# A change to a kernel

A Trainium2 kernel in raw Bass. Each change is traced through the code before it is run; then its result is given, and at the end why.

## The kernel

This version passes the check below. Parts that the changes do not touch are left out, as marked.

~~~python
from contextlib import ExitStack
import numpy as np
import concourse.bass as bass
from concourse import mybir
P = 128
F32 = mybir.dt.float32
BF16 = mybir.dt.bfloat16
ALU = mybir.AluOpType
ACT = mybir.ActivationFunctionType
AX = mybir.AxisListType.X
NB, T, D = 16, 256, 128
NTOK = NB * T
# ... lines 13 to 18 left out
C_ID, C_MEAN, C_TRI, C_COS, C_SIN = 0, 128, 256, 384, 640
# ... lines 20 to 37 left out
    up, lo = np.array([2.0 ** 36, 2.0 ** -17, 0.0]), np.array([0.0, -2.0 ** -16, -2.0 ** 37])
# ... lines 39 to 54 left out
        self.nc, self.ctx, self.ins = nc, ctx, ins
# ... lines 56 to 59 left out
        self.XT = self.sb("XT", [P, NTOK])
        self.HT = self.sb("HT", [P, NTOK])
        self.CST = self.sb("CST", [P, C_END])
        self.MOD = self.sb("MOD", [P, 4, 6, NB])
# ... lines 64 to 66 left out
        self.bank = [ctx.enter_context(nc.psum_tensor(f"bank{i}", [P, 512], F32)) for i in range(8)]
        self.ID = self.CST[:, C_ID:C_ID + P]
        self.MEAN = self.CST[:, C_MEAN:C_MEAN + P]
    def sb(self, name, shape, dt=F32, ctx=None):
        return (ctx or self.ctx).enter_context(self.nc.sbuf_tensor(name, shape, dt))
    def sem(self, name):
        if name not in self.sems:
            self.sems[name] = self.ctx.enter_context(self.nc.semaphore(name))
        return self.sems[name]
def start_phase(c, x_in):
    nc, b = c.nc, c.bank
    G = 4
# ... lines 79 to 85 left out
        XS = c.sb("XS", [P, NG, G, D], ctx=ctx)
# ... lines 87 to 89 left out
        x_turned, x_copied = c.sem("x_turned"), c.sem("x_copied")
        xv = x_in.rearrange("b (g p) d -> p (b g) d", p=P)
        block = ctx.enter_context(nc.Block())
        @block.sync
        def _(sp):
            sp.dma_start(c.CST[:, :], c.ins["consts"]).then_inc(const_in, 16)
            for g in range(NG):
                sp.dma_start(XS[:, g, :, :], xv[:, g * G:(g + 1) * G, :]).then_inc(x_landed[g], 16)
        @block.scalar
        def _(act):
            for l in range(4):
                act.dma_start(CT[:, l, :], c.ins[f"cT{l}"]).then_inc(mod_in, 16)
                act.dma_start(WM[:, l, :], c.ins[f"wmod{l}"]).then_inc(mod_in, 16)
            act.wait_ge(mod_in, 16 * 8)
            nc.scalar.activation(SC[:, :, :], CT[:, :, :], ACT.Silu).then_inc(silu_ready, 1)
        @block.gpsimd
        def _(pool):
            nc.gpsimd.memset(c.HALF[:, :], -0.5).then_inc(const_ready, 1)
            nc.gpsimd.memset(c.ONES[:, :], 1.0).then_inc(const_ready, 1)
        @block.tensor
        def _(pe):
            pe.wait_ge(const_in, 16)
            for g in range(NG):
                pe.wait_ge(x_landed[g], 16)
                if g >= 2:
                    pe.wait_ge(x_copied, g - 1)
                for k in range(G):
                    m = pe.transpose(b[g % 2][:, k * P:(k + 1) * P], XS[:, g, k, :], c.ID)
                m.then_inc(x_turned, 1)
            pe.wait_ge(silu_ready, 1)
            for l in range(4):
                for j in range(6):
                    m = pe.matmul(b[2][:, (l * 6 + j) * NB:(l * 6 + j + 1) * NB],
                                  WM[:, l, j * D:(j + 1) * D], SC[:, l, :], start=True, stop=True)
            m.then_inc(mod_mm, 1)
# ... lines 125 to 146 left out
    G = 4
# ... lines 148 to 150 left out
        XS = c.sb("XO", [P, NG, G, D], ctx=ctx)
        o_turned, o_copied, o_out = c.sem("o_turned"), c.sem("o_copied"), c.sem("o_out")
        block = ctx.enter_context(nc.Block())
        @block.tensor
        def _(pe):
            for g in range(NG):
                if g >= 2:
                    pe.wait_ge(o_copied, g - 1)
                for k in range(G):
                    t = g * G + k
                    m = pe.transpose(b[g % 2][:, k * P:(k + 1) * P], c.XT[:, t * P:(t + 1) * P], c.ID)
                m.then_inc(o_turned, 1)
        @block.vector
        def _(v):
            for g in range(NG):
                v.wait_ge(o_turned, g + 1)
                v.tensor_copy(XS[:, g, :, :].rearrange("p k d -> p (k d)"), b[g % 2][:, :]).then_inc(o_copied, 1)
        @block.sync
        def _(sp):
            for g in range(NG):
                sp.wait_ge(o_copied, g + 1)
                sp.dma_start(ov[:, g * G:(g + 1) * G, :], XS[:, g, :, :]).then_inc(o_out, 16)
            sp.wait_ge(o_out, 16 * NG)
class Signal:
    def __init__(self, sem):
        self.sem, self.base, self.per = sem, 0, 1
    def value(self, b, k=None):
        return b * self.per + (self.base + (self.per if k is None else k))
def after(eng, signal, b, k=None):
    value = signal.value(b, k)
    if not isinstance(value, int) or value > 0:
        eng.wait_ge(signal.sem, value)
def signals(c, **per):
    found = []
    for name, n in per.items():
        s = c.free.pop() if c.free else Signal(c.sem(name))
        s.per = n
        found.append(s)
    return found
def close(c, found, n=NB):
    for s in found:
        s.base += n * s.per
    c.free.extend(reversed(found))
def attention_phase(c, cfg):
    nc, bank = c.nc, c.bank
# ... lines 196 to 206 left out
    NS = NU // PK
    SV = HV if PK == 1 or HV == 16 else 2 * HV
    KROWS = P if causal else FREE
    R2 = cfg["CW"] // P
# ... lines 211 to 221 left out
        sb = lambda name, shape, dt=F32: c.sb(cfg["name"] + name, shape, dt, ctx)
# ... lines 223 to 255 left out
            LS, LE, NLAM = sb("LS", [P, 2, 16]), sb("LE", [P, 2, 16]), sb("NLAM", [P, 16])
            CSQ = sb("CSQ", [P, 2, 16, VW])
            CM, CR = sb("CM", [P, 2, 16]), sb("CR", [P, 2, 16])
        w_in, zeroed, vx_ones, sg_ready, sgm_ready, gate_mm, gate_ready, ls_ready, le_ready, lam_ready = (
            c.sem(cfg["name"][0:2] + n) if n in ("w_in", "zeroed", "vx_ones") else c.sem(n)
            for n in ("w_in", "zeroed", "vx_ones", "sg_ready", "sgm_ready", "gate_mm", "gate_ready",
                      "ls_ready", "le_ready", "lam_ready"))
        rows_in, rows_ready = c.sem(cfg["name"][0:2] + "rows_in"), c.sem(cfg["name"][0:2] + "rows_ready")
        S = signals(c, mean_ready=int(centered), xc_ready=int(centered), sq_ready=1, var_ready=1, ve_ready=1, rs_ready=1, dg_ready=1, bc_ready=1,
                    xn_ready=1, h_ready=1, qk_ready=QK, qk_copied=QK, half_ready=int(bool(rope)), rope_ready=int(bool(rope)),
                    hi_ready=R, res_ready=R, mid_ready=R, lo_ready=R, high_sent=32, mid_sent=32, parts_sent=16 * 10, high_sent_1=32 * (R - 1), mid_sent_1=32 * (R - 1), parts_sent_1=16 * 8 * (R - 1),
                    v_ready=1, v_copied=1, s_ready=NH, s_used=NH, nmq_ready=4 * int(causal), mt_ready=2, mhi_ready=2, mlo_ready=2, go=2,
                    st_ready=NH, p_ready=NH, pv_done=NU, ct_ready=NS, t_ready=NS, rc_ready=NS, cx_ready=NS,
                    dif_ready=2 * NS * DF, csq_ready=DF, cm_ready=2 * DF, cr_ready=DF, cxn_ready=DF,
# ... lines 270 to 296 left out
        tok = lambda b: slice(b * T, (b + 1) * T) if isinstance(b, int) else bass.ds(b * T, T)
        one = lambda b: slice(b, b + 1) if isinstance(b, int) else bass.ds(b, 1)
# ... lines 299 to 333 left out
        block = ctx.enter_context(nc.Block())
# ... lines 335 to 794 left out
def tok(b, n=T):
    return slice(b * n, (b + 1) * n) if isinstance(b, int) else bass.ds(b * n, n)
def one(b):
    return slice(b, b + 1) if isinstance(b, int) else bass.ds(b, 1)
def norm_phase(c, cfg, NT, LG=None, prefetch=()):
    nc, bank, SRC, centered = c.nc, c.bank, cfg["nsrc"], cfg["ncentered"]
    E = cfg.get("E", 0) if LG is not None else 0
    with ExitStack() as ctx:
        sb = lambda name, shape, dt=F32: c.sb(cfg["name"] + "n" + name, shape, dt, ctx)
# ... lines 804 to 807 left out
        S = signals(c, n_mean=int(centered), n_xc=int(centered), n_sq=1, n_var=1, n_ve=1, n_rs=1, n_dg=1, n_bc=1, n_xn=1,
                    n_h=1, n_copied=1, n_logits=int(E > 0), n_lg=int(E > 0))
        mean, xc, sq, var, ve, rs, dg, bc, xn, hr, copied, logits, lg = S
        w_in = c.sem(cfg["name"] + "n_w_in")
# ... lines 812 to 822 left out
        block = ctx.enter_context(nc.Block())
        @block.sync
        def _(sp):
            for dst, src in loads:
                sp.dma_start(dst, c.ins[src]).then_inc(w_in, 16)
            for dst, src, sem in prefetch:
                sp.dma_start(dst, c.ins[src]).then_inc(sem, 16)
# ... lines 830 to 868 left out
        def _(pool):
            def step(t, m):
                if has(-1, t):
                    d = (m - 1) % 2
                    after(pool, ve, t - 1)
                    after(pool, dg, t - 3)
                    nc.gpsimd.tensor_tensor(RS[:, d, :], VE[:, d, :], c.HALF[:, 0:2], ALU.pow).then_inc(rs.sem, 1)
            steps(pool, step)
        @block.scalar
        def _(act):
            def step(t, m):
                if has(0, t):
                    if centered:
                        after(act, xc, t)
                    after(act, var, t - 2)
                    nc.scalar.activation(SQ[:, m % 2, :], XC[:, m, :] if centered else SRC[:, tok(t)], ACT.Square).then_inc(sq.sem, 1)
                if has(-4, t):
                    after(act, hr, t - 4)
                    nc.scalar.copy(NT[:, tok(t - 4)], H[:, m % 4, :]).then_inc(copied.sem, 1)
            steps(act, step)
# ... lines 889 to 933 left out
NT_TILES = NTOK // P
def combine_phase(c, cfg, LG, CB3, CBF):
    nc, bank, E, name = c.nc, c.bank, cfg["E"], cfg["name"]
    N = NT_TILES
    G = 8
    with ExitStack() as ctx:
        sb = lambda nm, shape, dt=F32: c.sb(name + "c" + nm, shape, dt, ctx)
        PB, W = sb("PB", [P, N, E]), sb("W", [P, N, E])
        R1, R2, R3, R4 = (sb(f"R{k}", [P, N]) for k in range(4))
        GG = G if E == 64 else E
        KEY = sb("KEY", [P, N, GG])
        RK, SELG, CMP = sb("RK", [P, N, GG]), sb("SELG", [P, N, GG]), sb("CMP", [P, N, GG, GG])
# ... lines 946 to 949 left out
        if E == 64:
# ... lines 951 to 953 left out
            RUN = sb("RUN", [P, N, E])
# ... lines 955 to 958 left out
        block = ctx.enter_context(nc.Block())
        bc3 = lambda a, n: a.unsqueeze(2).to_broadcast([P, N, n])
        loads = [(BIAS[:, :], "rbias")] if E == 64 else []
        @block.sync
        def _(sp):
            for dst, src in loads:
                sp.dma_start(dst, c.ins[src]).then_inc(r_in, 16)
        @block.gpsimd
        def _(pool):
            nc.gpsimd.memset(CB3[:, :, :], 0.0).then_inc(r_z, 1)
# ... lines 969 to 1013 left out
        def _(v):
            count = [b0["step"]]
            def then(ins):
                count[0] += 1
                ins.then_inc(r_step, 1)
                v.wait_ge(r_step, count[0])
# ... lines 1020 to 1071 left out
            else:
# ... lines 1073 to 1079 left out
                if cfg["renorm"]:
# ... lines 1081 to 1083 left out
                    v.tensor_tensor(W[:, :, :], PB[:, :, :], bc3(R4[:, :], E), ALU.mult).then_inc(r_val, 1)
                else:
                    v.tensor_tensor(W[:, :, :], KEY[:, :, :], SELG[:, :, :], ALU.mult).then_inc(r_val, 1)
            c.counts["step"] = count[0]
            v.wait_ge(r_z, b0["z"] + 1)
            for k in range(NK + 1):
# ... lines 1090 to 1096 left out
                if k >= 1:
                    pl, t = piece(k - 1)
                    v.wait_ge(r_tm, b0["tm"] + k)
                    v.tensor_tensor(CB3[64:64 + EP, pl, t], TR[0:EP, k % 2, :], TM[0:EP, k % 2, :], ALU.subtract).then_inc(r_lo, 1)
# ... lines 1101 to 1104 left out
def experts_phase(c, cfg, NT, W1, W3, W2, CB3, CBF, w_in, nw):
    nc, bank, name = c.nc, c.bank, cfg["name"]
    NCH, sel, glu, fn = cfg["NCH"], cfg["sel"], cfg["glu"], cfg["fn"]
    F = 512
    NI = NTOK // F
    new = [s is not None and (m == 0 or sel[m - 1] != s) for m, s in enumerate(sel)]
    NBC = sum(new)
    kth = [sum(new[:m + 1]) - 1 for m in range(NCH)]
    gated = [s is not None for s in sel]
    NGT = sum(gated)
# ... lines 1115 to 1118 left out
    with ExitStack() as ctx:
        sb = lambda nm, shape, dt=F32: c.sb(name + "e" + nm, shape, dt, ctx)
        SG, HS, T1 = sb("SG", [P, 2, F]), sb("HS", [P, 4, F]), sb("T1", [P, F])
        SELB = sb("SELB", [P, max(NBC, 1), P], BF16)
        COL, FB, BPJ, TMP = sb("COL", [P, 1]), sb("FB", [P, NCH]), sb("BPJ", [8, P]), sb("TMP", [P, T])
# ... lines 1124 to 1129 left out
        S = signals(c, e_g=NCH, e_u=NCH * int(glu), e_act=NCH, e_bc=NBC, e_t1=NCH * int(glu), e_hs=NGT, e_dn=NCH,
# ... lines 1131 to 1137 left out
        def steps(eng, step):
            for i in range(2):
                step(i, i)
            with eng.Fori(0, (NI - 2) // 2) as k:
                for j in range(2):
                    step(k * 2 + (2 + j), j)
        block = ctx.enter_context(nc.Block())
        @block.sync
        def _(sp):
            for dst, src in small:
                sp.dma_start(dst, c.ins[src]).then_inc(s_in, 16)
        @block.gpsimd
# ... lines 1150 to 1155 stand in the diff
            pe.wait_ge(s_in, 16 * len(small))
            if NBC:
                pe.wait_ge(sel_in, 16)
            def up(i, j, m):
                q = (j * NCH + m) % 2
                x = NT[:, tok(i, F)]
                after(pe, act_done, i, m - 1)
                pe.matmul(bank[q][:, :], W1[:, m * P:(m + 1) * P], x, start=True, stop=True).then_inc(g_ready.sem, 1)
                if glu:
                    after(pe, t1_ready, i, m - 1)
# ... lines 1166 to 1175 left out
            def down(i, j, m):
# ... lines 1177 to 1184 left out
                if m == NCH - 1 and CBF is not None:
                    pe.matmul(bank[6 + j][:, :], BPJ[:, :], CBF[:, tok(i, F)], start=False, stop=True).then_inc(y_ready.sem, 1)
# ... lines 1187 to 1197 left out
        def _(act):
            act.wait_ge(s_in, 16 * len(small))
            def step(i, j):
                for m in range(NCH):
                    q = (j * NCH + m) % 2
                    after(act, g_ready, i, m + 1)
                    if glu:
                        after(act, t1_ready, i, m - 1)
                    elif gated[m]:
                        after(act, hs_ready, i - 1 if m == 0 else i, gi[(m - 1) % NCH])
                    if not gated[m]:
                        slot_used(act, i, m)
                    dst = HS[:, m % 4, :] if not gated[m] else SG[:, q, :]
                    nc.scalar.activation(dst, bank[q][:, :], fn, bias=FB[:, m:m + 1] if cfg.get("hbias") else 0.0)\
                        .then_inc(act_done.sem, 1)
            steps(act, step)
        @block.vector
        def _(v):
            v.wait_ge(s_in, 16 * len(small))
            def finish(i, j):
                after(v, y_ready if CBF is not None else dn_done, i)
                for n in range(2):
# ... lines 1220 to 1222 left out
                    if cfg.get("ybias") or cfg.get("plus"):
                        after(v, y_used, i, n)
                        if cfg.get("plus"):
                            v.scalar_tensor_tensor(TMP[:, :], y, COL[:, 0:1], c.HT[:, tok(b)], ALU.add, ALU.add).then_inc(y_tmp.sem, 1)
# ... lines 1227 to 1252 left out
def linear_attention_phase(c, NT):
    nc, bank = c.nc, c.bank
    N = NT_TILES
    with ExitStack() as ctx:
        sb = lambda nm, shape, dt=F32: c.sb("l" + nm, shape, dt, ctx)
        WQKV, BIAS, WO, BO = sb("WQKV", [P, 384]), sb("BIAS", [1, 384]), sb("WO", [P, P]), sb("BO", [P, 1])
        X, V, RL, EX, FQK = sb("X", [P, 2, P]), sb("V", [P, 2, P]), sb("RL", [P, 256]), sb("EX", [P, 256]), sb("F", [P, 2, 256])
# ... lines 1260 to 1262 left out
        w_in = c.sem("l_w_in")
        S = signals(c, l_x=1, l_p=1, l_v=1, l_rl=1, l_ex=1, l_f=1, l_m1=1, l_kv=1, l_ks=1, l_m2=1, l_num=1,
# ... lines 1265 to 1276 left out
        block = ctx.enter_context(nc.Block())
        @block.sync
        def _(sp):
            for dst, src in loads:
                sp.dma_start(dst, c.ins[src]).then_inc(w_in, 16)
# ... lines 1282 to 1321 left out
        def _(pool):
            def step(t, p):
                if has(1, t):
                    b, j = t + 1, 1 - p
                    fk = FQK[:, j, P:2 * P].rearrange("p (h d) -> p d h", d=8).unsqueeze(2).to_broadcast([P, 8, 8, 16])
                    vv = V[:, j, :].rearrange("p (h e) -> p e h", e=8).unsqueeze(1).to_broadcast([P, 8, 8, 16])
                    after(pool, vr, b)
                    after(pool, fr, b)
                    after(pool, kv, b - 2)
                    nc.gpsimd.tensor_tensor(M1[:, j, :, :, :], fk, vv, ALU.mult).then_inc(m1.sem, 1)
            steps(pool, step)
# ... lines 1333 to 1378 left out
def ffn(c, cfg):
    with ExitStack() as ctx:
        sb = lambda nm, shape, dt=F32: c.sb(cfg["name"] + nm, shape, dt, ctx)
        NCH, E = cfg["NCH"], cfg.get("E")
        NT = sb("NT", [P, NTOK])
        W1, W2 = sb("W1", [P, NCH * P]), sb("W2", [P, NCH, P])
        W3 = sb("W3", [P, NCH * P]) if cfg["glu"] else None
        w_in = c.sem(cfg["name"] + "w_in")
# ... lines 1387 to 1390 left out
        CBF = sb("CBF", [8, NTOK]) if cfg.get("ebias") else None
# ... lines 1392 to 1397 left out
def sparse_ffn(c, cfg):
    nc, bank = c.nc, c.bank
    E, N, CAP = 64, NT_TILES, cfg["CAP"]
    G, NQ, AHEAD = 8, 16, 8
    ROW, DUMMY = D + E, P
    NC4 = N // 4
    with ExitStack() as outer:
        ob = lambda nm, shape, dt=F32: c.sb("s" + nm, shape, dt, outer)
        W13, W2 = ob("W13", [P, E, P]), ob("W2", [P, E // 2, P])
        IDX = ob("IDX", [P, E], mybir.dt.int32)
        w_in = c.sem("s_w_in")
        XW = nc.dram_tensor("rows_and_weights", (DUMMY + NTOK, ROW), F32, kind="Internal").ap()
        ACC = [nc.dram_tensor(f"sums{a}", (DUMMY + NTOK, D), F32, kind="Internal").ap() for a in range(2)]
        token_rows = lambda a: a[DUMMY:DUMMY + NTOK, :].rearrange("(p n) d -> p n d", p=P)
        NT = c.HT
        with ExitStack() as ctx:
            sb = lambda nm, shape, dt=F32: c.sb("r" + nm, shape, dt, ctx)
            LG = sb("LG", [P, N, E])
            norm_phase(c, cfg, NT, LG, [(W13[:, :, :].rearrange("p e x -> p (e x)"), "w13_0", w_in),
                                        (W2[:, :, :].rearrange("p e x -> p (e x)"), cfg["w2"], w_in)])
            XTM, ZT = sb("XTM", [P, N, ROW]), sb("ZT", [P, D])
            PB, SFC, T1 = sb("PB", [P, N, E]), sb("SFC", [P, N, E]), sb("T1", [P, N, E])
            BIAS, M8 = sb("BIAS", [P, E]), sb("M8", [P, N, 8])
            M1, M2, CNT, GB, KEY, RK, SELG = (sb(nm, [P, N, 8]) for nm in ("M1", "M2", "CNT", "GB", "KEY", "RK", "SELG"))
            CMP = sb("CMP", [P, N, G, G])
            R1, R2 = sb("R1", [P, N]), sb("R2", [P, N])
            SEL, RUN = sb("SEL", [P, N, E], BF16), sb("RUN", [P, N, E], BF16)
            LOW, ONE = sb("LOW", [P, P], BF16), sb("ONE", [P, P], BF16)
# ... lines 1426 to 1429 left out
            TAB = sb("TAB", [P, 28])
# ... lines 1431 to 1459 left out
            def _(pool):
                nc.gpsimd.memset(ZT[:, :], 0.0).then_inc(zeroed.sem, 1)
                nc.gpsimd.memset(RUN[:, 0, :], 0.0).then_inc(zeroed.sem, 1)
                nc.gpsimd.memset(ONE[:, :], 1.0).then_inc(zeroed.sem, 1)
                nc.gpsimd.tensor_copy(LOW[:, :], c.CST[:, C_TRI:C_TRI + P]).then_inc(zeroed.sem, 1)
            @block.scalar
            def _(act):
                nc.scalar.activation(PB[:, :, :], LG[:, :, :], ACT.Sigmoid).then_inc(pb_ready.sem, 1)
                for g in range(8):
                    after(act, x_turned, 0, g + 1)
                    nc.scalar.copy(XTM[:, 4 * g:4 * g + 4, 0:D], bank[g % 2][:, :].rearrange("p (n d) -> p n d", n=4)).then_inc(x_copied.sem, 1)
# ... lines 1471 to 1501 left out
                def then(ins):
                    count[0] += 1
                    ins.then_inc(step_done.sem, 1)
                    after(v, step_done, 0, count[0])
# ... lines 1506 to 1590 left out
        with ExitStack() as ctx:
            sb = lambda nm, shape, dt=F32: c.sb("x" + nm, shape, dt, ctx)
            XG, XT4, SG, HM = sb("XG", [P, AHEAD, 4, ROW]), sb("XGT", [P, 2, 4, P]), sb("SG", [P, 2, 4, 64]), sb("HM", [P, 2, 4, 64])
            HTR, Y, LD = sb("HTR", [P, 2, 2, P]), sb("Y", [P, 4, 4, D]), sb("LD", [P, 2, N, D])
            LS = sb("LS", [P, 2, 4, D])
# ... lines 1596 to 1598 left out
            rows_in, added, sums_in = [c.sem(f"s_rows{k}") for k in range(AHEAD)], [c.sem(f"s_added{a}") for a in range(2)], S2[0:8]
# ... lines 1600 to 1602 left out
            def _(pool):
                def gather(e):
                    q = e // 4
                    nc.gpsimd.indirect_dma_start(XG[:, q % AHEAD, e % 4, :], None, XW[:, :], bass.IndirectOffsetOnAxis(IDX[:, e:e + 1], 0),
                                                 bounds_check=DUMMY + NTOK - 1, oob_is_err=True).then_inc(rows_in[q % AHEAD], 16)
                def scatter(e):
                    if e >= 2:
                        pool.wait_ge(added[e % 2], 16 * (e // 2))
                    nc.gpsimd.indirect_dma_start(ACC[e % 2][:, :], bass.IndirectOffsetOnAxis(IDX[:, e:e + 1], 0), Y[:, e // 4 % 4, e % 4, :], None,
                                                 bounds_check=DUMMY + NTOK - 1, oob_is_err=True, compute_op=ALU.add).then_inc(added[e % 2], 16)
# ... lines 1613 to 1621 left out
            def _(pe):
# ... lines 1623 to 1657 left out
                for g in range(8):
# ... lines 1659 to 1663 left out
                    mm.then_inc(sum_turned.sem, 1)
            @block.scalar
            def _(act):
                for t in range(NQ + 1):
                    q = t
                    if q < NQ:
                        after(act, turned, 0, q + 1)
                        if q >= 2:
                            after(act, up_done, 0, q - 1)
                        nc.scalar.copy(XT4[:, q % 2, :, :].rearrange("p k t -> p (k t)"), bank[q % 2][:, :]).then_inc(turned_copied.sem, 1)
                    q = t - 1
                    if q >= 0:
                        after(act, up_done, 0, q + 1)
                        if q >= 2:
                            after(act, h_done, 0, q - 1)
                        nc.scalar.activation(SG[:, q % 2, :, :], bank[2 + q % 2][:, :].rearrange("p (k x) -> p k x", k=4)[:, :, 0:64], ACT.Silu)\
                            .then_inc(silu_done.sem, 1)
            @block.vector
            def _(v):
                for t in range(NQ + 2):
                    q = t
                    if q < NQ:
                        after(v, silu_done, 0, q + 1)
                        v.wait_ge(rows_in[q % AHEAD], 64 * (q // AHEAD + 1))
                        if q >= 2:
                            after(v, h_turned, 0, q - 1)
                        for k in range(4):
                            made = v.scalar_tensor_tensor(HM[:, q % 2, k, :], SG[:, q % 2, k, :], XG[:, q % AHEAD, k, D + 4 * q + k:D + 4 * q + k + 1],
                                                          bank[2 + q % 2][:, k * P + 64:(k + 1) * P], ALU.mult, ALU.mult)
                        made.then_inc(h_done.sem, 1)
# ... lines 1694 to 1700 left out
                    if 0 <= q < NQ:
                        after(v, down_done, 0, q + 1)
                        if q >= 4:
                            for a in range(2):
                                v.wait_ge(added[a], 16 * 2 * (q - 3))
                        for h in range(2):
                            made = v.tensor_copy(Y[:, q % 4, h:4:2, :], bank[4 + 2 * (q % 2) + h][:, 0:2 * P].rearrange("p (k d) -> p k d", k=2))
                        made.then_inc(y_copied.sem, 1)
                l = cfg["layer"]
                def update(g):
                    after(v, sum_turned, 0, g + 1)
                    for n in range(2):
                        b = 2 * g + n
                        v.scalar_tensor_tensor(c.XT[:, tok(b)], bank[g % 2][:, n * T:(n + 1) * T], c.MOD[:, l, cfg["gmod"], one(b)], c.XT[:, tok(b)],
                                               ALU.mult, ALU.add).then_inc(x_updated.sem, 1)
                for g in range(8):
# ... lines 1717 to 1719 left out
                    v.tensor_tensor(LS[:, g % 2, :, :], LD[:, 0, 4 * g:4 * g + 4, :], LD[:, 1, 4 * g:4 * g + 4, :], ALU.add).then_inc(summed.sem, 1)
                    if g:
                        update(g - 1)
                update(7)
            @block.sync
            def _(sp):
                for a in range(2):
                    sp.wait_ge(added[a], 16 * E // 2)
                for g in range(8):
                    for a in range(2):
# ... lines 1730 to 1735 stand in the diff
        c = Chip(nc, ctx, ins)
        nc.disable_value_cache = True
        start_phase(c, ins["x"])
        ln = dict(centered=True, eps=1e-5)
        xnorm = dict(nsrc=c.XT, ncentered=True, neps=1e-5)
        hnorm = dict(nsrc=c.HT, ncentered=True, neps=1e-5)
        rms = dict(nsrc=c.HT, ncentered=False, neps=1.1920928955078125e-07)
        attention_phase(c, dict(ln, name="a0", score_slots=13, layer=0, NH=16, HK=16, HV=16, VW=8, CW=128, causal=True,
                                gate="gate0", wq="wq0", wk="wk0", wv="wv0", wo="wo0", src=c.XT, dst=c.XT))
# ... lines 1745 to 1753 stand in the diff
        attention_phase(c, dict(name="a4", score_slots=13, layer=2, centered=False, eps=rms["neps"], NH=16, HK=16, HV=4, VW=8, CW=128,
                                causal=True, rope=True, plain=True, gain="g1", wq="wq4", wk="wk4", wv="wv4", wo="wo4",
                                src=c.HT, dst=c.HT))
        ffn(c, dict(rms, name="f2", layer=2, gmod=5, ngain="g2", wr="wr2", E=4, renorm=True, NCH=12,
                    sel=[m // 3 for m in range(12)], glu=True, fn=ACT.Silu, w1="w1_2", w3="w3_2", w2="w2_2",
                    selector="sel2", plus=True))
        norm_phase(c, dict(xnorm, name="h3", layer=3, nmod=0), c.HT)
        with ExitStack() as part:
            NT = c.sb("NT3", [P, NTOK], F32, part)
            norm_phase(c, dict(hnorm, name="i3", ngain="ln1w", nshift="ln1b"), NT)
            linear_attention_phase(c, NT)
        ffn(c, dict(hnorm, name="f4", layer=3, gmod=2, ngain="ln2w", nshift="ln2b", NCH=4, sel=[None] * 4, glu=False,
                    fn=ACT.Gelu, w1="w1_4", w2="w2_4", hbias="hb4", ybias="yb4", plus=True))
        ffn(c, dict(xnorm, name="f3", layer=3, nmod=3, gmod=5, wr="wr3", E=8, renorm=False, NCH=11,
                    sel=list(range(11)), glu=True, fn=ACT.Silu, w1="w1_3", w3="w3_3", w2="w2_3", selector="sel3"))
        end_phase(c, out)
def layout(x):
# ... lines 1771 to 1803 left out
    i["wk4"] = f(np.concatenate([heads(wk, 16), heads(swap(wk), 16)], 1))
    i["wv4"], i["wo4"], i["g1"], i["g2"] = f(np.repeat(x["L2_ffn_wv"].reshape(D, 4, 1, HD), 2, axis=2).reshape(D, -1)), f(x["L2_ffn_wo"]), col(x["L2_ffn_g1"]), col(x["L2_ffn_g2"])
    i["wqkv3"] = f(np.concatenate([x[f"L3_attn_w{k}"] for k in "qkv"], 1))
    i["bqkv3"] = f(np.concatenate([x[f"L3_attn_b{k}"] for k in "qkv"]).reshape(1, -1))
    i["wo3"], i["bo3"] = f(x["L3_attn_wo"]), col(x["L3_attn_bo"])
    for n in ("ln1", "ln2"):
        i[n + "w"], i[n + "b"] = col(x[f"L3_attn_{n}_w"]), col(x[f"L3_attn_{n}_b"])
    up = lambda w: f(w.transpose(1, 0, 2).reshape(D, -1))
    down = lambda w: f(w.reshape(-1, P, D).transpose(1, 0, 2).reshape(P, -1))
    chunks = lambda b: f(b.reshape(-1, P).T)
# ... lines 1814 to 1828 stand in the diff
    w, a, e = r // 64, r // 8 % 8, r % 8
    for k in range(8):
        s[:, k], s[:, 8 + k], s[:, 16 + k] = e == k, a == k, (e == k) * np.where(w, 1.0, 32.0)
    s[:, 24], s[:, 25], s[:, 26] = r + 1, r, 96 - r
    return s
def selector(E, width, n):
    s = np.zeros((P, n, P), np.float32)
    for m in range(n):
        for p in range(P):
            s[(m * P + p) // width % 32:P:32, m, p] = 1.0
    return s.reshape(P, -1)
def kernel(**inputs):
# ... lines 1841 to 1844 left out
    ins = {n: nc.dram_tensor(f"in_{n}", a.shape, mybir.dt.from_np(a.dtype), kind="ExternalInput").ap()
# ... lines 1846 to 1850 left out
~~~

## The check

Each version is built for the chip and then run in the instruction-level simulator with its race detector on. The run must end, and the outputs must be finite and agree with the reference within bounds. A version can fail by a data race, a semaphore race, a deadlock, NaN or inf, wrong values, a read of memory that it has not written, or a refusal by the build. The simulator fills memory that was never written with NaN and refuses most reads of bytes that still belong to an earlier tile.

## Change 1, to the kernel above

~~~diff
--- before.py
+++ after.py
@@ -1150,6 +1150,13 @@
         def _(pool):
             if NBC:
                 nc.gpsimd.dma_start(SELB[:, :, :].rearrange("p k x -> p (k x)"), c.ins[cfg["selector"]]).then_inc(sel_in, 16)
+            if cfg.get("rows"):
+                rows, slot, place, rows_out = cfg["rows"]
+                for n in range(NT_TILES):
+                    for k in range(2):
+                        nc.gpsimd.indirect_dma_start(place[:, :], bass.IndirectOffsetOnAxis(slot[:, k, n:n + 1], 0), rows[:, k, n, :], None,
+                                                     bounds_check=place.shape[0] - 1, oob_is_err=True).then_inc(rows_out, 16)
+                pool.wait_ge(rows_out, 16 * 2 * NT_TILES)
         @block.tensor
         def _(pe):
             pe.wait_ge(w_in, 16 * nw)
@@ -1730,6 +1737,294 @@
                         sp.dma_start(LD[:, a, 4 * g:4 * g + 4, :], token_rows(ACC[a])[:, 4 * g:4 * g + 4, :]).then_inc(sums_in[g].sem, 16)
     close(c, S, 1)
     close(c, S2, 1)
+def routed_ffn(c, cfg):
+    nc, bank = c.nc, c.bank
+    E, N, G, TILE = 8, NT_TILES, 8, 2 * P
+    TILES = 2 * NTOK // TILE + E
+    ROW, DUMMY, RING = D + 4, P, 8
+    NCH = 36
+    l = cfg["layer"]
+    NT = c.HT
+    I32 = mybir.dt.int32
+    with ExitStack() as outer:
+        ob = lambda nm, shape, dt=F32: c.sb("g" + nm, shape, dt, outer)
+        W1, W2 = ob("W1", [P, 4 * P]), ob("W2", [P, NCH, P])
+        w_in, rows_out = c.sem("g_w_in"), c.sem("g_rows_out")
+        CBF, XTM = ob("CBF", [8, NTOK]), ob("XTM", [P, 2, N, ROW])
+        SLOT, EXPERT, TAB = ob("SLOT", [P, 2, N], I32), ob("EXPERT", [P, TILES], I32), ob("TAB", [P, N + TILES + 1])
+        WALL = c.ins[cfg["w1"]]
+        XS = nc.dram_tensor("rows_by_slot", (TILES * TILE, ROW), F32, kind="Internal").ap()
+        ACC = [nc.dram_tensor(f"routed{a}", (DUMMY + NTOK, D), F32, kind="Internal").ap() for a in range(2)]
+        token_rows = lambda a: a[DUMMY:DUMMY + NTOK, :].rearrange("(p n) d -> p n d", p=P)
+        with ExitStack() as ctx:
+            sb = lambda nm, shape, dt=F32: c.sb("u" + nm, shape, dt, ctx)
+            LG = sb("LG", [P, N, E])
+            norm_phase(c, cfg, NT, LG, [(W1[:, :], "w1_1s", w_in), (W2[:, :, :].rearrange("p m d -> p (m d)"), cfg["w2"], w_in)])
+            ZB = sb("ZB", [P, 2112])
+            PB, KEY, W = sb("PB", [P, N, E]), sb("KEY", [P, N, E]), sb("W", [P, N, E])
+            RK, SELG, CMP = sb("RK", [P, N, E]), sb("SELG", [P, N, E]), sb("CMP", [P, N, E, E])
+            SEL, LOW, ONE = sb("SEL", [P, N, E], BF16), sb("LOW", [P, P], BF16), sb("ONE", [P, P], BF16)
+            SUM = sb("SUM", [P, 2, N, E])
+            CUM = sb("CUM", [P, 2, E])
+            NI, NS, NF, BASE = sb("NI", [P, E], I32), sb("NS", [P, E], I32), sb("NF", [P, E]), sb("BASE", [P, E])
+            R1, R2 = sb("R1", [P, N]), sb("R2", [P, N])
+            RP = sb("RP", [P, 2, N])
+            TE = sb("TE", [P, TILES, E])
+            TF = sb("TF", [P, TILES])
+            S = signals(c, g_tab=16, g_zeroed=3, g_zero_out=16 * 9, g_shifted=1, g_exp=1, g_turned=8, g_copied=8, g_sel=1, g_pos=1, g_w=1,
+                        g_w_turned=8, g_w_copied=8, g_step=0)
+            (tab_in, zeroed, zero_out, shifted, exp_done, x_turned, x_copied, sel_ready, pos_ready, w_ready, w_turned, w_copied,
+             step_done) = S
+            bc3 = lambda a: a.unsqueeze(2).to_broadcast([P, N, E])
+            bcn = lambda a: a.unsqueeze(1).to_broadcast([P, N, E])
+            flat = lambda a: a.rearrange("p n e -> p (n e)")
+            block = ctx.enter_context(nc.Block())
+            @block.sync
+            def _(sp):
+                sp.dma_start(TAB[:, :], c.ins["tiles8"]).then_inc(tab_in.sem, 16)
+                after(sp, zeroed, 0, 1)
+                rows = XS.rearrange("(p n) d -> p (n d)", p=P)
+                for k in range(5):
+                    sp.dma_start(rows[:, 2112 * k:2112 * k + 2112], ZB[:, :]).then_inc(zero_out.sem, 16)
+                for a in range(2):
+                    rows = ACC[a].rearrange("(p n) d -> p (n d)", p=P)
+                    for k in range(2):
+                        sp.dma_start(rows[:, 2112 * k:2112 * k + 2112], ZB[:, :]).then_inc(zero_out.sem, 16)
+                after(sp, zero_out, 0, 16 * 9)
+            @block.gpsimd
+            def _(pool):
+                nc.gpsimd.memset(ZB[:, :], 0.0).then_inc(zeroed.sem, 1)
+                nc.gpsimd.memset(ONE[:, :], 1.0).then_inc(zeroed.sem, 1)
+                nc.gpsimd.tensor_copy(LOW[:, :], c.CST[:, C_TRI:C_TRI + P]).then_inc(zeroed.sem, 1)
+            @block.scalar
+            def _(act):
+                after(act, shifted, 0, 1)
+                nc.scalar.activation(PB[:, :, :], PB[:, :, :], ACT.Exp).then_inc(exp_done.sem, 1)
+                for g in range(8):
+                    after(act, x_turned, 0, g + 1)
+                    rows = bank[g % 2][:, :].rearrange("p (n d) -> p n d", n=4)
+                    nc.scalar.copy(XTM[:, 0, 4 * g:4 * g + 4, 0:D], rows)
+                    nc.scalar.copy(XTM[:, 1, 4 * g:4 * g + 4, 0:D], rows).then_inc(x_copied.sem, 1)
+                for g in range(8):
+                    after(act, w_turned, 0, g + 1)
+                    nc.scalar.copy(CBF[0:E, tok(g, 512)], bank[2 + g % 2][0:E, :]).then_inc(w_copied.sem, 1)
+            @block.tensor
+            def _(pe):
+                for g in range(8):
+                    if g >= 2:
+                        after(pe, x_copied, 0, g - 1)
+                    for k in range(4):
+                        t = 4 * g + k
+                        mm = pe.transpose(bank[g % 2][:, k * P:(k + 1) * P], NT[:, t * P:(t + 1) * P], c.ID)
+                    mm.then_inc(x_turned.sem, 1)
+                after(pe, zeroed, 0, 3)
+                after(pe, sel_ready, 0, 1)
+                pe.matmul(bank[4][:, 0:N * E], LOW[:, :], flat(SEL[:, :, :]), start=True, stop=True)
+                pe.matmul(bank[5][:, 0:N * E], ONE[:, :], flat(SEL[:, :, :]), start=True, stop=True).then_inc(pos_ready.sem, 1)
+                after(pe, w_ready, 0, 1)
+                for g in range(8):
+                    if g >= 2:
+                        after(pe, w_copied, 0, g - 1)
+                    for n in range(4):
+                        mm = pe.transpose(bank[2 + g % 2][0:E, n * P:(n + 1) * P], W[:, 4 * g + n, :], c.ID)
+                    mm.then_inc(w_turned.sem, 1)
+            @block.vector
+            def _(v):
+                count = [0]
+                def then(ins):
+                    count[0] += 1
+                    ins.then_inc(step_done.sem, 1)
+                    after(v, step_done, 0, count[0])
+                then(v.tensor_reduce(R1[:, :], LG[:, :, :], AX, ALU.max))
+                v.tensor_tensor(PB[:, :, :], LG[:, :, :], bc3(R1[:, :]), ALU.subtract).then_inc(shifted.sem, 1)
+                after(v, exp_done, 0, 1)
+                then(v.tensor_reduce(R1[:, :], PB[:, :, :], AX, ALU.add))
+                then(v.reciprocal(R2[:, :], R1[:, :]))
+                then(v.tensor_tensor(KEY[:, :, :], PB[:, :, :], bc3(R2[:, :]), ALU.mult))
+                for a in range(E):
+                    if a:
+                        v.tensor_tensor(CMP[:, :, a, 0:a], KEY[:, :, 0:a], KEY[:, :, a:a + 1].to_broadcast([P, N, a]), ALU.is_ge)
+                    made = v.tensor_tensor(CMP[:, :, a, a:E], KEY[:, :, a:E], KEY[:, :, a:a + 1].to_broadcast([P, N, E - a]), ALU.is_gt)
+                then(made)
+                then(v.tensor_reduce(RK[:, :, :], CMP[:, :, :, :], AX, ALU.add))
+                v.tensor_scalar(SEL[:, :, :], RK[:, :, :], 1.5, None, ALU.is_lt).then_inc(sel_ready.sem, 1)
+                then(v.tensor_scalar(SELG[:, :, :], RK[:, :, :], 1.5, None, ALU.is_lt))
+                then(v.tensor_tensor(PB[:, :, :], KEY[:, :, :], SELG[:, :, :], ALU.mult))
+                then(v.tensor_reduce(R1[:, :], PB[:, :, :], AX, ALU.add))
+                then(v.reciprocal(R2[:, :], R1[:, :]))
+                made = v.tensor_tensor(W[:, :, :], PB[:, :, :], bc3(R2[:, :]), ALU.mult)
+                made.then_inc(w_ready.sem, 1)
+                after(v, pos_ready, 0, 1)
+                then(v.tensor_copy(SUM[:, 0, :, :], bank[5][:, 0:N * E].rearrange("p (n e) -> p n e", e=E)))
+                for r in range(5):
+                    k, a, b = 1 << r, r % 2, 1 - r % 2
+                    v.tensor_copy(SUM[:, b, 0:k, :], SUM[:, a, 0:k, :])
+                    then(v.tensor_tensor(SUM[:, b, k:N, :], SUM[:, a, k:N, :], SUM[:, a, 0:N - k, :], ALU.add))
+                then(v.tensor_scalar(NI[:, :], SUM[:, 1, N - 1, :], TILE - 1.0, None, ALU.add))
+                then(v.tensor_scalar(NS[:, :], NI[:, :], 8, None, ALU.arith_shift_right))
+                then(v.tensor_copy(CUM[:, 0, :], NS[:, :]))
+                then(v.tensor_copy(NF[:, :], NS[:, :]))
+                for r in range(3):
+                    k, a, b = 1 << r, r % 2, 1 - r % 2
+                    v.tensor_copy(CUM[:, b, 0:k], CUM[:, a, 0:k])
+                    then(v.tensor_tensor(CUM[:, b, k:E], CUM[:, a, k:E], CUM[:, a, 0:E - k], ALU.add))
+                then(v.tensor_tensor(BASE[:, :], CUM[:, 1, :], NF[:, :], ALU.subtract))
+                then(v.tensor_scalar(BASE[:, :], BASE[:, :], float(TILE), 1.0, ALU.mult, ALU.add))
+                then(v.tensor_tensor(SUM[:, 1, :, :], SUM[:, 1, :, :], bcn(BASE[:, :]), ALU.add))
+                then(v.tensor_tensor(SUM[:, 1, :, :], SUM[:, 1, :, :], bank[5][:, 0:N * E].rearrange("p (n e) -> p n e", e=E), ALU.subtract))
+                then(v.tensor_tensor(SUM[:, 1, :, :], SUM[:, 1, :, :], bank[4][:, 0:N * E].rearrange("p (n e) -> p n e", e=E), ALU.add))
+                then(v.tensor_tensor(SUM[:, 0, :, :], SUM[:, 1, :, :], SELG[:, :, :], ALU.mult))
+                then(v.tensor_reduce(RP[:, 0, :], SUM[:, 0, :, :], AX, ALU.max))
+                then(v.tensor_reduce(R1[:, :], SUM[:, 0, :, :], AX, ALU.add))
+                then(v.tensor_tensor(RP[:, 1, :], R1[:, :], RP[:, 0, :], ALU.subtract))
+                then(v.tensor_scalar(SLOT[:, :, :], RP[:, :, :], -1.0, None, ALU.add))
+                after(v, tab_in, 0, 16)
+                for k in range(2):
+                    then(v.tensor_tensor(KEY[:, :, :], SUM[:, 0, :, :], bc3(RP[:, k, :]), ALU.is_equal))
+                    then(v.tensor_tensor(KEY[:, :, :], KEY[:, :, :], W[:, :, :], ALU.mult))
+                    v.tensor_copy(XTM[:, k, :, D], TAB[:, 0:N])
+                    then(v.tensor_reduce(XTM[:, k, :, D + 1], KEY[:, :, :], AX, ALU.add))
+                then(v.tensor_tensor(TE[:, :, :], TAB[:, N:N + TILES].unsqueeze(2).to_broadcast([P, TILES, E]),
+                                     CUM[:, 1, :].unsqueeze(1).to_broadcast([P, TILES, E]), ALU.is_ge))
+                then(v.tensor_reduce(TF[:, :], TE[:, :, :], AX, ALU.add))
+                then(v.tensor_scalar(EXPERT[:, :], TF[:, :], E - 1.0, None, ALU.min))
+                after(v, w_copied, 0, 8)
+                after(v, x_copied, 0, 8)
+                step_done.per = count[0]
+        close(c, S, 1)
+        experts_phase(c, dict(cfg, name="f1", NCH=4, sel=[None] * 4, glu=False, hbias="hb1s", rows=(XTM, SLOT, XS, rows_out)),
+                      NT, W1, None, W2[:, 32:36, :], None, CBF, w_in, 2)
+        with ExitStack() as ctx:
+            sb = lambda nm, shape, dt=F32: c.sb("y" + nm, shape, dt, ctx)
+            XG, XT2, HS = sb("XG", [P, RING, 2, ROW]), sb("XT", [P, 2, TILE]), sb("HS", [P, 2, 4, TILE])
+            Y, ID2, FB = sb("Y", [P, 4, 2, D]), sb("ID", [P, 4, 2], I32), sb("FB", [P, 32])
+            WT = sb("WT", [P, 4, 4 * P])
+            LD, LS = sb("LD", [P, 2, N, D]), sb("LS", [P, 2, 4, D])
+            S2 = signals(c, **{f"s_sums{g}": 32 for g in range(8)}, y_b_in=16, y_turned=TILES, y_t_copied=TILES, y_up=2 * TILES,
+                         y_h=2 * TILES, y_down=TILES, y_y=TILES, s_summed=8, s_sum_turned=8, s_x=16)
+            sums_in = S2[0:8]
+            b_in, turned, turned_copied, up_done, h_done, down_done, y_copied, summed, sum_turned, x_updated = S2[8:]
+            weights_in = [c.sem(f"y_weights{k}") for k in range(4)]
+            rows_in, added = [c.sem(f"s_rows{k}") for k in range(RING)], [c.sem(f"s_added{a}") for a in range(2)]
+            ROWS0, ADDED0 = 64 * 2, 16 * 32
+            block = ctx.enter_context(nc.Block())
+            @block.sync
+            def _(sp):
+                sp.dma_start(FB[:, :], c.ins["hb1r"]).then_inc(b_in.sem, 16)
+                for j in range(TILES):
+                    expert = sp.value_load(EXPERT[0:1, j:j + 1], min_val=0, max_val=E - 1)
+                    if j >= 4:
+                        after(sp, up_done, 0, 2 * j - 6)
+                    sp.dma_start(WT[:, j % 4, :], WALL[:, bass.ds(expert * 512, 512)]).then_inc(weights_in[j % 4], 16)
+                    if j >= RING:
+                        after(sp, y_copied, 0, j - RING + 1)
+                    sp.dma_start(XG[:, j % RING, :, :], XS[j * TILE:(j + 1) * TILE, :].rearrange("(p s) d -> p s d", p=P))\
+                        .then_inc(rows_in[j % RING], 16)
+                for a in range(2):
+                    sp.wait_ge(added[a], ADDED0 + 16 * TILES)
+                for g in range(8):
+                    for a in range(2):
+                        sp.dma_start(LD[:, a, 4 * g:4 * g + 4, :], token_rows(ACC[a])[:, 4 * g:4 * g + 4, :]).then_inc(sums_in[g].sem, 16)
+            @block.gpsimd
+            def _(pool):
+                for j in range(TILES):
+                    after(pool, y_copied, 0, j + 1)
+                    for a in range(2):
+                        if j:
+                            pool.wait_ge(added[a], ADDED0 + 16 * j)
+                        nc.gpsimd.indirect_dma_start(ACC[a][:, :], bass.IndirectOffsetOnAxis(ID2[:, j % 4, a:a + 1], 0), Y[:, j % 4, a, :], None,
+                                                     bounds_check=DUMMY + NTOK - 1, oob_is_err=True, compute_op=ALU.add).then_inc(added[a], 16)
+            @block.tensor
+            def _(pe):
+                for t in range(TILES + 2):
+                    j = t - 1
+                    if 0 <= j < TILES:
+                        pe.wait_ge(weights_in[j % 4], 16 * (j // 4 + 1))
+                        after(pe, turned_copied, 0, j + 1)
+                        for m in range(4):
+                            if m % 2 == 0 and j >= 2:
+                                after(pe, h_done, 0, 2 * j - 3 + m // 2)
+                            mm = pe.matmul(bank[2 + j % 2 * 2 + m // 2][:, m % 2 * TILE:(m % 2 + 1) * TILE],
+                                           WT[:, j % 4, m * P:(m + 1) * P], XT2[:, j % 2, :], start=True, stop=True)
+                            if m % 2:
+                                mm.then_inc(up_done.sem, 1)
+                    j = t
+                    if j < TILES:
+                        pe.wait_ge(rows_in[j % RING], ROWS0 + 16 * (j // RING + 1))
+                        if j >= 2:
+                            after(pe, turned_copied, 0, j - 1)
+                        for s in range(2):
+                            mm = pe.transpose(bank[j % 2][:, s * P:(s + 1) * P], XG[:, j % RING, s, 0:D], c.ID)
+                        mm.then_inc(turned.sem, 1)
+                    j = t - 2
+                    if 0 <= j:
+                        expert = pe.value_load(EXPERT[0:1, j:j + 1], min_val=0, max_val=E - 1)
+                        after(pe, h_done, 0, 2 * j + 2)
+                        if j >= 2:
+                            after(pe, y_copied, 0, j - 1)
+                        for s in range(2):
+                            for m in range(4):
+                                w2 = W2[:, bass.ds(expert * 4 + m, 1), :].rearrange("p m d -> p (m d)")
+                                mm = pe.matmul(bank[6 + j % 2][:, s * P:(s + 1) * P], HS[:, j % 2, m, s * P:(s + 1) * P], w2,
+                                               start=(m == 0), stop=(m == 3))
+                        mm.then_inc(down_done.sem, 1)
+                for g in range(8):
+                    after(pe, summed, 0, g + 1)
+                    if g >= 2:
+                        after(pe, x_updated, 0, 2 * (g - 1))
+                    for k in range(4):
+                        mm = pe.transpose(bank[g % 2][:, k * P:(k + 1) * P], LS[:, g % 2, k, :], c.ID)
+                    mm.then_inc(sum_turned.sem, 1)
+            @block.scalar
+            def _(act):
+                after(act, b_in, 0, 16)
+                for j in range(TILES):
+                    expert = act.value_load(EXPERT[0:1, j:j + 1], min_val=0, max_val=E - 1)
+                    if j >= 2:
+                        after(act, down_done, 0, j - 1)
+                    for m in range(4):
+                        if m % 2 == 0:
+                            after(act, up_done, 0, 2 * j + 1 + m // 2)
+                        made = nc.scalar.activation(HS[:, j % 2, m, :], bank[2 + j % 2 * 2 + m // 2][:, m % 2 * TILE:(m % 2 + 1) * TILE],
+                                                    ACT.Gelu_apprx_tanh, bias=FB[:, bass.ds(expert * 4 + m, 1)])
+                        if m % 2:
+                            made.then_inc(h_done.sem, 1)
+            @block.vector
+            def _(v):
+                for t in range(TILES + 2):
+                    j = t
+                    if j < TILES:
+                        after(v, turned, 0, j + 1)
+                        if j >= 2:
+                            after(v, up_done, 0, 2 * j - 2)
+                        v.tensor_copy(XT2[:, j % 2, :], bank[j % 2][:, 0:TILE]).then_inc(turned_copied.sem, 1)
+                    j = t - 2
+                    if 0 <= j:
+                        after(v, down_done, 0, j + 1)
+                        v.wait_ge(rows_in[j % RING], ROWS0 + 16 * (j // RING + 1))
+                        if j >= 4:
+                            for a in range(2):
+                                v.wait_ge(added[a], ADDED0 + 16 * (j - 3))
+                        v.tensor_scalar(ID2[:, j % 4, :], XG[:, j % RING, :, D], TAB[:, N + TILES:N + TILES + 1], None, ALU.max)
+                        for s in range(2):
+                            made = v.tensor_scalar(Y[:, j % 4, s, :], bank[6 + j % 2][:, s * P:(s + 1) * P], XG[:, j % RING, s, D + 1:D + 2], None,
+                                                   ALU.mult)
+                        made.then_inc(y_copied.sem, 1)
+                def update(g):
+                    after(v, sum_turned, 0, g + 1)
+                    for n in range(2):
+                        b = 2 * g + n
+                        v.scalar_tensor_tensor(c.XT[:, tok(b)], bank[g % 2][:, n * T:(n + 1) * T], c.MOD[:, l, cfg["gmod"], one(b)], c.XT[:, tok(b)],
+                                               ALU.mult, ALU.add).then_inc(x_updated.sem, 1)
+                for g in range(8):
+                    after(v, sums_in[g], 0, 32)
+                    if g >= 2:
+                        after(v, sum_turned, 0, g - 1)
+                    v.tensor_tensor(LS[:, g % 2, :, :], LD[:, 0, 4 * g:4 * g + 4, :], LD[:, 1, 4 * g:4 * g + 4, :], ALU.add).then_inc(summed.sem, 1)
+                    if g:
+                        update(g - 1)
+                update(7)
+        close(c, S2, 1)
 _OUT = (NB, T, D)
 def build(nc, ins, out):
     with ExitStack() as ctx:
@@ -1745,9 +2040,8 @@
         sparse_ffn(c, dict(xnorm, name="f0", layer=0, nmod=3, gmod=5, wr="wr0", E=64, CAP=128, w2="w2_0"))
         attention_phase(c, dict(ln, name="a1", score_slots=28, layer=1, NH=32, HK=32, HV=16, VW=16, CW=256, causal=True, diff=True,
                                 cscale="cscale", wq="wq1", wk="wk1", wv="wv1", wo="wo1", src=c.XT, dst=c.XT))
-        ffn(c, dict(xnorm, name="f1", layer=1, nmod=3, gmod=5, wr="wr1", E=8, renorm=True, NCH=36,
-                    sel=[m // 4 for m in range(32)] + [None] * 4, glu=False, fn=ACT.Gelu_apprx_tanh,
-                    w1="w1_1", w2="w2_1", selector="sel1", hbias="hb1", ybias="yb1", ebias="eb1"))
+        routed_ffn(c, dict(xnorm, name="f1", layer=1, nmod=3, gmod=5, wr="wr1", E=8, fn=ACT.Gelu_apprx_tanh,
+                           w1="w1_1", w2="w2_1", ybias="yb1", ebias="eb1"))
         attention_phase(c, dict(ln, name="a2", score_slots=13, layer=2, NH=16, HK=1, HV=1, VW=8, CW=128, causal=False,
                                 bq="bq2", bv="bv2", bo="bo2", wq="wq2", wk="wk2", wv="wv2", wo="wo2", src=c.XT, dst=c.XT))
         norm_phase(c, dict(xnorm, name="h2", layer=2, nmod=3), c.HT)
@@ -1814,15 +2108,17 @@
     i["w13_0"], i["w2_0"] = up(np.concatenate([x["L0_ffn_w_gate"], x["L0_ffn_w_up"]], 2)), down(x["L0_ffn_w_down"])
     i["slots"], i["tiles"] = slot_tables(), bits16(np.broadcast_to(np.repeat(np.arange(NT_TILES), 64), (P, NT_TILES * 64)))
     i["wr0"], i["rbias"] = f(x["L0_ffn_gate_w"].T), f(np.broadcast_to(x["L0_ffn_gate_bias"], (P, 64)))
-    i["w1_1"] = f(np.concatenate([up(x["L1_ffn_Wfc"]), x["L1_ffn_Wfc_s"]], 1))
+    i["w1_1"], i["w1_1s"] = up(x["L1_ffn_Wfc"]), f(x["L1_ffn_Wfc_s"])
     i["w2_1"] = f(np.concatenate([down(x["L1_ffn_Wproj"]), down(x["L1_ffn_Wproj_s"])], 1))
-    i["hb1"] = f(np.concatenate([chunks(x["L1_ffn_bfc"]), chunks(x["L1_ffn_bfc_s"])], 1))
+    i["hb1r"], i["hb1s"] = chunks(x["L1_ffn_bfc"]), chunks(x["L1_ffn_bfc_s"])
+    p = np.arange(P, dtype=np.float32)[:, None]
+    i["tiles8"] = f(np.concatenate([P + p * NT_TILES + np.arange(NT_TILES)[None, :], np.broadcast_to(np.arange(40)[None, :], (P, 40)), p], 1).astype(np.float32))
     i["wr1"], i["yb1"], i["eb1"] = f(x["L1_ffn_Wr"]), col(x["L1_ffn_bproj_s"]), f(x["L1_ffn_bproj"])
     i["w1_2"], i["w3_2"], i["w2_2"], i["wr2"] = up(x["L2_ffn_w1"]), up(x["L2_ffn_w3"]), down(x["L2_ffn_w2"]), f(x["L2_ffn_gate"])
     i["w1_3"], i["w3_3"], i["w2_3"], i["wr3"] = up(x["L3_ffn_w1"]), up(x["L3_ffn_w3"]), down(x["L3_ffn_w2"]), f(x["L3_ffn_w_router"].T)
     i["w1_4"], i["w2_4"] = f(x["L3_attn_fc_w"]), down(x["L3_attn_proj_w"])
     i["hb4"], i["yb4"] = chunks(x["L3_attn_fc_b"]), col(x["L3_attn_proj_b"])
-    i["sel1"], i["sel2"], i["sel3"] = selector(8, 128, 8), selector(4, 128, 4), selector(8, 176, 11)
+    i["sel2"], i["sel3"] = selector(4, 128, 4), selector(8, 176, 11)
     return i
 def slot_tables():
     s, r = np.zeros((P, 28), np.float32), np.arange(P)
~~~

### Trace

1. Hunks in order.
- The `experts_phase` pool block gains 64 indirect scatters of `rows[:, k, n, :]` to `place`, counted on `rows_out`.
- `routed_ffn` is new. Its router block uses banks 0-5. It then calls `experts_phase` for the shared expert, and a tile block uses banks 0-7 and the semaphores `y_weights*`, `s_rows*`, `s_added*`.
- `build` calls it for f1.
- `layout` splits `w1_1`/`w1_1s` and `hb1r`/`hb1s`, adds `tiles8`, and drops `sel1`.

2. Sizes. TILES = 8192/256 + 8 = 40. Rounding each of 8 experts up to 256 slots needs at most 40 tiles.
- XS has 10240 x 132 floats, or 10560 per DRAM row group of 128, and 5 x 2112 = 10560.
- ACC has 4224 x 128, or 4224 per group, and 2 x 2112 = 4224. That makes 5 + 4 = 9 DMAs, and `16 * 9` agrees.
- `tiles8` has 32 + 40 + 1 = 73 columns, matching `TAB`.
- The largest block holds roughly 70 KiB outer, 67 KiB inner and some 40 KiB of chip tensors, well below 208 KiB.

3. Names. The 13 `g_*` signals unpack into 13 names. S2 holds 8 + 10 and ten names follow. `w_in` gets two prefetches and nw is 2. With `sel=[None] * 4`, NBC = 0, so the missing `selector` key is not reached, and `gi` is not indexed in the printed code. `ebias` and `ybias` keep their sources. Is `c.HT` free as NT? a1 uses `c.XT` for both ends and `h2` rewrites HT afterwards, so yes.

4. Router block. Vector subtracts into PB and increments `shifted`; Scalar takes the exponent; Vector waits for `exp_done`. Each dependent Vector step goes through `then`. W is written with `w_ready` only, but many awaited Vector steps stand between it and the `KEY * W` step, and that queue is strict FIFO. Banks 0/1 pass from PE to Scalar on `x_turned`/`x_copied`. Bank 4 is written before bank 5, which carries `pos_ready`. Banks 2/3 go through `w_turned`/`w_copied`. Each Vector subtract or add there has one PSUM input.

5. Prefix sums. Rounds r = 0..4 write halves 1,0,1,0,1, so the total is in `SUM[:, 1]`. Three rounds leave CUM in half 1. BASE = 256 * (CUM - NF) + 1, and the later -1 gives zero-based slots if LOW is strictly triangular; the table lines are left out. Unselected entries are 0 and selected ones are at least 1, so max and sum-minus-max give two distinct slots. All values are exact below 2^24. `NS` shifts int32 by 8 with source and destination both int32, matching TILE = 256. TE counts the experts whose end is at or before tile j, and unused tiles clamp to 7.

6. Row contents. Which columns of XTM are written? Scalar writes `0:D` for both k, and Vector writes `D` and `D + 1`. ROW is D + 4, so columns 130 and 131 have no writer, yet `rows[:, k, n, :]` sends all 132. Their later readers: transposes take `0:D`, ID2 takes `D`, and Y takes `D + 1`. No arithmetic reads them, so no output can depend on them. XTM lies beyond the first 75 KiB or so of SBUF, where the large attention and sparse tensors were placed before, so those bytes probably hold finite old data. Whether a pure DMA of them is refused is not shown by the printed code. This stays open as a risk.

7. Scatters to XS. The zeroing is awaited by `after(sp, zero_out, 0, 16 * 9)` before that block ends. The 64 scatters hit distinct slots, so they need no order among themselves, and `pool.wait_ge(rows_out, 1024)` wants the full count of 64 x 16. A detector that took each scatter as covering the whole tensor would object, but the real rows are disjoint.

8. Carried bases. Sparse runs 4 gathers x 16 per q with two q per slot: 128 = `64 * 2`. Each `added` got 32 x 16 = 512 = `16 * 32`. Both constants match.

9. Sync loop. At j=4 the WT slot 0 wait is up_done 2, so tile 0 is finished. At j=8 XG slot 0 waits for y_copied 1. At j=39 the waits are up_done 72, which is tile 35, and y_copied 32, which is tile 31. A slot's next DMA is issued only after its last one was consumed, so no in-flight pair shares a semaphore count.

10. PE loop. At t=0 it transposes tile 0. At t=1 up(0) waits for turned_copied 1, then tile 1 is transposed. At t=2, up(1), transpose 2 (wait turned_copied 1), then down(0) with h_done 2. For tile j=20 the halves wait for h_done 37 and 38, which are the two halves of tile 18. Down(j) waits for y_copied j-1, tile j-2 in bank `6 + j % 2`. At t=41, down(39) waits for h_done 80. Starting the second column range of a bank clears only bits, and the first group there has finished, so its data stay.

11. Scalar and Vector. HS slot j%2 is reused after down_done j-1, which is tile j-2. XT2 waits for up_done 2j-2, again tile j-2. Does a cycle form? PE iteration t places up(t-1) and transpose t before down(t-2), while Vector iteration t takes transpose t first and y(t-2) second. Every wait points at earlier work.

12. Accumulation. Pool waits for y_copied j+1 and for `ADDED0 + 16 * j`, so accumulates on one ACC never overlap. Vector rewrites Y and ID2 slot j%4 after `ADDED0 + 16 * (j - 3)`, tile j-4 landed. Within one DMA, do indices repeat? Each tile has one expert and a token occurs once per expert; padding rows read token 0 and become row p through max, all distinct and below DUMMY. Their weight is zero.

13. Layout of values. Slot p*2+s enters XG[p, s], its transpose fills columns s*P+p, and down returns it on partition p. `P + p*32 + n` matches `token_rows` and LD. Biases come through `expert*4+m` in FB; the output bias comes from BPJ x CBF in the shared phase.

14. Tail. Sync waits for both `added` at 1152. Each `sums_in` reaches 32. Banks 0/1 are free, because up(39) waited for turned_copied 40. LS slots wait for sum_turned g-1, and x_updated reaches 16.

15. Registers. There are 40 `value_load` calls each on SP, PE and Scalar with static bounds. How the builder frees their registers is not printed, and the Trainium skill does not say.

16. Weighing. Arithmetic, counts and ordering all agree. The riskiest new access is the DMA of XTM's two padding columns; its effect on values is closed by `XG[:, j % RING, s, 0:D]` and the readers of D and D+1. Register use and conservative scatter tracking are lesser doubts. The forecast is a pass, with the padding read as the likeliest way to fail.

Verdict before the run: it passes the check (chance of passing: 66 in 100).

### Result

The version read memory that it had not written, or went out of bounds.

~~~text
RuntimeError: Attempt to read data for sbuf tensor gXTM (id: 145) accessed memory that's potentially conflicting with
  - a1QH (line 71, 
~~~

## Trying a fix

Step 6 found this fault: in XTM, columns 130 and 131 of ROW = 132 have no writer, yet all 132 are scattered. The message names that tensor, `gXTM` (id 145). Its bytes still belong to `a1QH`, whose line 71 is the `return` in `sb`; the text is cut there. A repair can write both columns first.

~~~diff
--- before.py
+++ after.py
@@ -1772,5 +1772,5 @@
             TE = sb("TE", [P, TILES, E])
             TF = sb("TF", [P, TILES])
-            S = signals(c, g_tab=16, g_zeroed=3, g_zero_out=16 * 9, g_shifted=1, g_exp=1, g_turned=8, g_copied=8, g_sel=1, g_pos=1, g_w=1,
+            S = signals(c, g_tab=16, g_zeroed=4, g_zero_out=16 * 9, g_shifted=1, g_exp=1, g_turned=8, g_copied=8, g_sel=1, g_pos=1, g_w=1,
                         g_w_turned=8, g_w_copied=8, g_step=0)
             (tab_in, zeroed, zero_out, shifted, exp_done, x_turned, x_copied, sel_ready, pos_ready, w_ready, w_turned, w_copied,
@@ -1795,4 +1795,5 @@
             def _(pool):
                 nc.gpsimd.memset(ZB[:, :], 0.0).then_inc(zeroed.sem, 1)
+                nc.gpsimd.memset(XTM[:, :, :, D + 2:ROW], 0.0).then_inc(zeroed.sem, 1)
                 nc.gpsimd.memset(ONE[:, :], 1.0).then_inc(zeroed.sem, 1)
                 nc.gpsimd.tensor_copy(LOW[:, :], c.CST[:, C_TRI:C_TRI + P]).then_inc(zeroed.sem, 1)
@@ -1818,5 +1819,5 @@
                         mm = pe.transpose(bank[g % 2][:, k * P:(k + 1) * P], NT[:, t * P:(t + 1) * P], c.ID)
                     mm.then_inc(x_turned.sem, 1)
-                after(pe, zeroed, 0, 3)
+                after(pe, zeroed, 0, 4)
                 after(pe, sel_ready, 0, 1)
                 pe.matmul(bank[4][:, 0:N * E], LOW[:, :], flat(SEL[:, :, :]), start=True, stop=True)
~~~

The memset fills columns 130 and 131 of both copies, so every byte of each scattered row has a writer. Tensor waits for all four increments before the block ends; the ZB memset stays first, so Sync's wait for one still means ZB, and `g_zeroed=4` keeps the carried base right. No space is added. The scatters never completed a run before, so a conservative overlap report on XS, or a later fault in the tile block, remains the main risk. Chance of passing: 66 in 100.

The patched version stopped with an error in the simulator.

~~~text
RuntimeError: Attempt to update semaphore #184 s_rows0 but it's being used by a software dma
~~~

### A second try, on top of the first

The first fault, the unwritten columns of `gXTM`, no longer shows; another that it hid does. The message names semaphore #184, `s_rows0`. `sparse_ffn` increments `s_rows{k}` by `nc.gpsimd.indirect_dma_start`, a software DMA. In `routed_ffn`, `rows_in` takes the same names, but `sp.dma_start(XG[:, j % RING, :, :], ...)` is issued from Sync, so a hardware DMA updates them, first at j = 0. The carried count `ROWS0` = 64 * 2 was right; the kind of DMA was not. A repair can count these loads on semaphores that no software DMA uses. Signals from `c.free` likely supply eight without new semaphores, where fresh names would take more of the limited set. Each gets 16 * 40 / 8 = 80 increments. `s_added` may stay, since Pool issues its DMAs in both phases, and `y_weights` is new.

~~~diff
--- before.py
+++ after.py
@@ -1902,11 +1902,13 @@
             WT = sb("WT", [P, 4, 4 * P])
             LD, LS = sb("LD", [P, 2, N, D]), sb("LS", [P, 2, 4, D])
-            S2 = signals(c, **{f"s_sums{g}": 32 for g in range(8)}, y_b_in=16, y_turned=TILES, y_t_copied=TILES, y_up=2 * TILES,
+            S2 = signals(c, **{f"s_sums{g}": 32 for g in range(8)}, **{f"y_rows{k}": 16 * TILES // RING for k in range(RING)},
+                         y_b_in=16, y_turned=TILES, y_t_copied=TILES, y_up=2 * TILES,
                          y_h=2 * TILES, y_down=TILES, y_y=TILES, s_summed=8, s_sum_turned=8, s_x=16)
             sums_in = S2[0:8]
-            b_in, turned, turned_copied, up_done, h_done, down_done, y_copied, summed, sum_turned, x_updated = S2[8:]
+            rows_in = S2[8:8 + RING]
+            b_in, turned, turned_copied, up_done, h_done, down_done, y_copied, summed, sum_turned, x_updated = S2[8 + RING:]
             weights_in = [c.sem(f"y_weights{k}") for k in range(4)]
-            rows_in, added = [c.sem(f"s_rows{k}") for k in range(RING)], [c.sem(f"s_added{a}") for a in range(2)]
-            ROWS0, ADDED0 = 64 * 2, 16 * 32
+            added = [c.sem(f"s_added{a}") for a in range(2)]
+            ADDED0 = 16 * 32
             block = ctx.enter_context(nc.Block())
             @block.sync
@@ -1921,5 +1923,5 @@
                         after(sp, y_copied, 0, j - RING + 1)
                     sp.dma_start(XG[:, j % RING, :, :], XS[j * TILE:(j + 1) * TILE, :].rearrange("(p s) d -> p s d", p=P))\
-                        .then_inc(rows_in[j % RING], 16)
+                        .then_inc(rows_in[j % RING].sem, 16)
                 for a in range(2):
                     sp.wait_ge(added[a], ADDED0 + 16 * TILES)
@@ -1952,5 +1954,5 @@
                     j = t
                     if j < TILES:
-                        pe.wait_ge(rows_in[j % RING], ROWS0 + 16 * (j // RING + 1))
+                        after(pe, rows_in[j % RING], 0, 16 * (j // RING + 1))
                         if j >= 2:
                             after(pe, turned_copied, 0, j - 1)
@@ -2003,5 +2005,5 @@
                     if 0 <= j:
                         after(v, down_done, 0, j + 1)
-                        v.wait_ge(rows_in[j % RING], ROWS0 + 16 * (j // RING + 1))
+                        after(v, rows_in[j % RING], 0, 16 * (j // RING + 1))
                         if j >= 4:
                             for a in range(2):
~~~

Sync's row loads now count on eight pooled signals, in the way `sums_in` already does for hardware DMAs. `after` adds the carried base, and `close` advances it by 80, the exact total of five loads per slot, so later phases keep their counts. The slot waits are unchanged. A pooled semaphore once used by a software DMA in a left-out line would bring the same refusal, and the tile block's register loads, races and values are still untested. Chance of passing: 71 in 100.

The patched version passed the check.

The pass confirms both repairs together: every column that the scatters send has a writer, and Sync's row loads no longer share semaphores with the gathers. Both faults are cured, and the tables and buffers keep the sizes that the change gave them. The price is one small memset and eight more pooled signals. That the pool could supply them was a guess at left-out lines, marked as likely. The patched version was not run on a chip.

## Why change 1 failed

Two rules decide. The first is in the check's own text: the simulator refuses most reads of bytes that still belong to an earlier tile; a DMA that only copies them is a read too. That the refused read is the first scatter is likely, since the message does not name the instruction.

The second comes from the second run: a semaphore in use by a software DMA may not be updated by a hardware DMA. The Trainium skill's page on DMA says who generates the descriptors: GpSimd's cores for a DMA issued from Pool, hardware for one issued from Sync. Carrying the right count over does not change that kind.

Before the change, f1 went through `ffn` without these scatters, and in the printed lines only Pool's gathers incremented `s_rows{k}`.

On a chip the two stale values would only travel to `XS` and `XG`. The printed readers take `0:D`, `D` and `D + 1:D + 2`, so by the code no output depends on them. A chip was not run.

The trace in hindsight. Step 6 found the place but left it open as a risk where the check's text decides it: "Whether a pure DMA of them is refused is not shown by the printed code". The test applied was whether an output depends on the bytes, while the rule asks only whether they are read.

Step 16 names the padding read as the likeliest way to fail, yet forecasts a pass. Closing the effect on values does not make the read allowed. Step 6's own list of writers, set beside the full-row operand of the scatter, was enough to forecast the refusal.

The second fault lay behind step 8. It compares the carried counts, 128 and 512, and rightly finds that both match, but it does not compare the engines that issue the DMAs. The gathers and both sets of accumulates come from Pool, so `s_added` is sound; the loads that reuse `s_rows{k}` come from Sync. The patched version keeps the counts of step 9 and moves only those loads to other semaphores. The recounted sizes and semaphore values of steps 2, 8, 9, 10 and 14 hold.

To carry over. When a change pads a row and a DMA sends whole rows, compare the written columns with the columns sent: under this checker an unwritten pad in reused SBUF is refused even if nothing uses it later. When it reuses a DMA semaphore, check as well as the counts whether the old and the new DMAs are both software or both hardware; the issuing engines tell.
